# A change to a kernel

A Trainium2 kernel in raw Bass. Each change is traced through the code before it is run; then its result is given, and at the end why.

## The inputs

From the reference program:

~~~python
kernel_name = 'mk_flamingo_gated_d2_seqx_r2_d05e49'
~~~

The reference program's inputs, by name, type and shape:

~~~text
x: float32 [2, 2048, 512]
ctx_1024: float32 [2, 77, 512]
mask_BxS2_bf0: bool [2, 77]
g_xattn: float32 [2]
g_ffn: float32 [2]
L0_xattn_W: float32 [512, 512]
L0_xattn_b: float32 [512]
L0_ffn_w_up: float32 [2048, 512]
L0_ffn_w_down: float32 [512, 2048]
L1_xattn_Wq: float32 [512, 512]
L1_xattn_bq: float32 [512]
L1_xattn_Wkv: float32 [512, 1024]
L1_xattn_bkv: float32 [1024]
L1_xattn_Wout: float32 [512, 512]
L1_xattn_bout: float32 [512]
L1_ffn_gate_w: float32 [2048, 512]
L1_ffn_up_w: float32 [2048, 512]
L1_ffn_down_w: float32 [512, 2048]
L1_ffn_s_in: float32 [1]
L1_ffn_s_in_down: float32 [1]
~~~

## The kernel

This version passes the check below. Parts that the changes do not touch are left out, as marked.

~~~python
import numpy as np
import concourse.bass as bass
from concourse import mybir
from contextlib import ExitStack
F32, F16, BF16, F8 = mybir.dt.float32, mybir.dt.float16, mybir.dt.bfloat16, mybir.dt.float8e4
U8, U16, U32 = mybir.dt.uint8, mybir.dt.uint16, mybir.dt.uint32
ALU = mybir.AluOpType
ACT = mybir.ActivationFunctionType
AX = mybir.AxisListType
P = 128
B, S, D = 2, 2048, 512
M = 77
F = 2048
KD = D // P
KF = F // P
TILES = 4
T = TILES * P
GROUPS = B * S // T
HEADS, HD = 16, 32
HC = P // HD
NC = HEADS // HC
BLOCK = 16
PIECES = F * D // (P * F)
LN_EPS, RMS_EPS = 1e-5, 1e-8
FP4_MAX, FP8_MAX = 6.0, 448.0
SHRINK = 2.0 ** -14
ROUND8 = 1.5 * 2.0 ** 20
FP4_PIECES = [(n, i) for n in range(3) for i in range(PIECES)]
QUANT_PARTS = 5
# ... lines 30 to 36 stand in the diff
UPS_A = 8
UP_AT = {T2_AT + 2 + i: i for i in range(UPS_A)}
LAG_MX, LAG_S = 1, 5
LAG_V = LAG_S + 2
LAG_ON, LAG_OT, LAG_OTL, LAG_OUT, LAG_X3 = (LAG_V + i for i in (1, 2, 3, 4, 5))
VAR4_AT = NC + NC - 1 + LAG_X3 + 1
# ... lines 43 to 50 stand in the diff
TANH_UNITS = 4
GU_AT = {TILE_AT[t] + n: 4 * t + n for t in range(TILES) for n in range(4)}
QUANT_SLOTS = [TILE_AT[t] + 4 for t in range(TILES - 1)]
UPS_AT = {0: (8,), 1: (9,), 2: (10,), 3: (11,), 5: (12, 13, 14, 15)}
# ... lines 55 to 65 left out
SLOT_Q = TILE_AT[-1] + 4
SLOT_LOAD, SLOT_STORE0, STORE1_AT = 17, SLOT_Q, LATE_OUT + 1
SLOT_STATS1, SLOT_NORM1 = SLOT_Q, SLOT_Q + 2
X4_AT = {0: (0, 1), 1: (2,), 2: (3,), 3: (4,)}
LAST_QUANT_AT = {SLOT_Q: 0, SLOT_Q + 1: 1, SLOT_Q + 3: 2, SLOT_Q + 4: 3}
DOWN4_FIRST, DOWN4_LAST = {QUANT_SLOTS[1]: 0}, {QUANT_SLOTS[2]: 1, SLOT_Q: 2}
OUT4_AT = {TILE_AT[3] + 2: 1, SLOT_Q + NC: 2}
SLOTS = SLOT_Q + NC + 1
# ... lines 74 to 83 left out
def build(nc, x, ctx_t, ctx_n, mask, gates, s_in_r, w0, w0_t, b0_c, w_up_t, w_dn_t, wq, bq_c, wkv, bk_c, mask_t,
          bv_r, wout, bout_r, gate_w, up_w, down_w, out):
    with ExitStack() as ctx:
        def sb(name, shape, dt):
            return ctx.enter_context(nc.sbuf_tensor(name, shape, dt))
        w_up = sb("w_up", [P, KD, F], F8)
        w_dn = sb("w_dn", [P, KF, D], F8)
        w_gate = sb("w_gate", [P, KD, F], BF16)
        w_gup = sb("w_gup", [P, KD, F], BF16)
        w_down = sb("w_down", [P, KF, D], BF16)
        w_q = [sb(f"w_q{i}", [P, KD, D], F16) for i in range(2)]
# ... lines 95 to 101 stand in the diff
        mx = sb("mx", [P, 2, P], BF16)
        mask_u8, mcol = sb("mask_u8", [M, B], U8), sb("mcol", [M, B], F32)
        row_one = sb("row_one", [P, P], F16)
        crow = sb("crow", [P, B, M], F16)
        row_one_b = sb("row_one_b", [P, P], BF16)
        mrow = sb("mrow", [P, B, HC, M], BF16)
        borow = sb("borow", [P, D], F16)
# ... lines 109 to 115 left out
        bq, bk, b0 = cols("bq", KD), cols("bk", KD), cols("b0", KD)
# ... lines 117 to 125 left out
        xt = [sb(f"xt{i}", [P, KD, T], F16) for i in range(2)]
        region = sb("region", [P, 2 * KF * T], F16)
        half = KF * T
        def f16_at(at, *dims):
            return region[:, at:at + dims[0] * dims[1]].rearrange("p (a b) -> p a b", a=dims[0])
        hn = [f16_at(i * 2 * F, 2, F) for i in range(2)]
        ht = [f16_at(half + i * 2 * F, 2, F).rearrange("p a (f t) -> p a f t", f=KF) for i in range(2)]
        stage_w = region[:, :].bitcast(F32)
# ... lines 134 to 152 stand in the diff
               for i in range(2)]
        stats = sb("stats", [P, 2, TILES, 6], F32)
        mv = sb("mv", [P, 2, TILES, 2], F32)
        ve, rstd = sb("ve", [P, 2, TILES], F32), sb("rstd", [P, 2, TILES], F32)
        rn, nm1, rs1, rr1 = (cols(n, TILES) for n in ("rn", "nm1", "rs1", "rr1"))
        ms, rms, rr2 = (cols(n, TILES) for n in ("ms", "rms", "rr2"))
        ssq = sb("ssq", [P, TILES, CHUNKS], F32)
        ve2, sdev = sb("ve2", [P, 2, TILES], F32), sb("sdev", [P, 2, TILES], F32)
        nm3 = sb("nm3", [P, 2, MXR], F32)
        rr3 = cols("rr3", HEADS)
        hid = sb("hid", [P, F], F32)
        pair = sb("pair", [P, 2, F], F16)
# ... lines 165 to 168 left out
        th = sb("th", [P, 2, D], F32)
        NB = F // BLOCK
# ... lines 171 to 176 left out
        kept_w = [a[:, at:at + 2 * NW].bitcast(F32) for a, at in ((flat_down, 0), (flat_down, 2 * NW), (flat_hqt, 0))]
        scale_w = [a[:, at:at + 2 * NW] for a, at in ((flat_down, 4 * NW), (flat_down, 6 * NW), (flat_hqt, 2 * NW))]
# ... lines 179 to 181 left out
        ct = xb[:, 0:2, :].rearrange("p a d -> p (a d)")[:, 0:KD * B * M].rearrange("p (k n) -> p k n", k=KD)
        et = g32[:, :, :].rearrange("p a d -> p (a d)")[:, 0:KD * B * M].rearrange("p (k n) -> p k n", k=KD)
        mask_b = xqt_rows[0:1, 2, :].bitcast(U8)[:, 0:B * M].rearrange("p (b m) -> p b m", b=B)
        w0_s = stage_w[:, 0:2048].rearrange("p (k d) -> p k d", k=KD)
        w0t_s = stage_w[:, 2048:4096].rearrange("p (k d) -> p k d", k=KD)
        wkv_s = stage_w[:, 4096:8192].rearrange("p (k d) -> p k d", k=KD)
        spare_w = spare.rearrange("p (k d) -> p k d", k=KD)
# ... lines 189 to 201 stand in the diff
        ahead = dict(stored=per["stored"])
        sm = {n: ctx.enter_context(nc.semaphore("p_" + n)) for n in names}
        sg = {n: ctx.enter_context(nc.semaphore("g_" + n)) for n in per}
        def tile_at(n, lag):
            t, c = divmod(n - lag, NC)
            return t if c == NC - 1 and 0 <= t < TILES else None
# ... lines 208 to 212 left out
        def want_ht(eng, g, t):
            want(eng, ("ht_even", "ht_odd")[t % 2], g, 32 * (t // 2 + 1))
        def want(eng, name, g, k=None):
            eng.wait_ge(sg[name], g * per[name] + (per[name] if k is None else k) + ahead.get(name, 0))
        x_g_ap = x.rearrange("b (g t p) d -> g b p t d", t=TILES // B, p=P)
        out_g_ap = out.rearrange("b (g t p) d -> g b p t d", t=TILES // B, p=P)
        block = ctx.enter_context(nc.Block())
        @block.sync
        def _(sp):
            def load(dst, src, name):
                sp.dma_start(dst, src).then_inc(sm[name], 16)
            def load_x(g):
                for b in range(B):
                    sp.dma_start(xin[:, 2 * b:2 * b + 2, :], x_g_ap[g, b]).then_inc(sg["xin"], 16)
            def chunks(w, k):
                return w.rearrange("(k p) d -> p k d", k=k)
            def load_piece(dst, n, i, m):
                name = f"loaded_piece{m % 2}"
                w = (gate_w, up_w, down_w)[n]
                if n < 2:
                    load(dst.rearrange("p (c d) -> p c d", c=TILES),
                         w.rearrange("(c p) d -> p c d", p=P)[:, TILES * i:TILES * (i + 1), :], name)
                else:
                    load(dst, w[i * P:(i + 1) * P, :], name)
            load(ct.rearrange("p k (b m) -> p k b m", b=B), ctx_t.rearrange("(k p) b m -> p k b m", p=P), "loaded_w0t")
# ... lines 238 to 240 left out
            for dst, src in ((gate_in, gates), (s_in, s_in_r), (bq, bq_c), (bk, bk_c)):
                load(dst[:, :], src, "loaded_small")
            sp.sem_inc(sg["stored"], ahead["stored"])
# ... lines 244 to 250 left out
            load(spare.rearrange("p (k d) -> p k d", k=KD), chunks(wout, KD), "loaded_o")
            for i in range(2):
                load(stage_dn[i].rearrange("p (k d) -> p k d", k=KF // 2),
                     chunks(w_dn_t, KF)[:, i * KF // 2:(i + 1) * KF // 2, :], "loaded_dn")
            sp.wait_ge(sm["ctx_psum"], 3)
            load(stage_w.rearrange("p (k f) -> p k f", k=KD), chunks(w_up_t, KD), "loaded_up")
            load_x(0)
            sp.wait_ge(sm["split"], 1)
            for m, (n, i) in enumerate(FP4_PIECES):
                if m < 2:
                    sp.wait_ge(sm["ctx_done"], 2)
# ... lines 262 to 272 stand in the diff
                if n == 2:
                    sp.dma_start_transpose(w_down[:, :, i * P:(i + 1) * P], hq[:, :]).then_inc(sm["wt_done"], 16)
                else:
                    for t in range(TILES):
                        c = TILES * i + t
                        sp.dma_start_transpose((w_gate, w_gup)[n][:, :, c * P:(c + 1) * P],
                                               hq[:, t * D:(t + 1) * D]).then_inc(sm["wt_done"], 16)
            def turn_ht(g, t):
                done = ("ht_even", "ht_odd")[t % 2]
                for i, made in enumerate(("hh", "hl")):
                    want(sp, made, g, CHUNKS * (t + 1))
                    if t >= 2 and i == 0:
                        want(sp, "dn", g, t - 1)
                    sp.dma_start_transpose(ht[i][:, t % 2], hn[i][:, t % 2]).then_inc(sg[done], 16)
            for m, (n, i) in enumerate(FP4_PIECES):
                if m < 2:
                    sp.wait_ge(sm["wmax_part"], len(FP4_PIECES) - 1 + m)
                else:
                    sp.wait_ge(sm["piece_read"], m - 1)
                load_piece(piece_in[m % 2], n, i, m)
                if m >= 2:
                    turn(m - 2)
                if m in HT_AFTER:
# ... lines 296 to 312 stand in the diff
                    want(sp, "xqt", g, 16)
                sp.dma_start_transpose(xqt[:, 2 * h:2 * h + 2].rearrange("p t k c -> p (t k) c"),
                                       hq[:, 2 * h * D:2 * (h + 1) * D]).then_inc(sg["xqt"], 16)
            def turn_h(g, t):
                want(sp, "hq", g, t + 1)
                if t:
                    want(sp, "dn4", g, t)
                sp.dma_start_transpose(hqt[:, :, :], hq[:, :]).then_inc(sg["hqt"], 16)
            def turn_last(g, a):
                want(sp, "hq", g, TILES + a)
                want(sp, "gu", g)
                sp.dma_start_transpose(last_t[:, a * KF // 2:(a + 1) * KF // 2, :],
                                       hq[:, 2 * a * D:2 * (a + 1) * D]).then_inc(sm[f"last_turn{a}"], 16)
            def turns(g, g1):
                turn_x(g, 0)
                if g1 is not None:
                    turn_ht(g1, 0)
                    turn_ht(g1, 1)
                turn_x(g, 1)
                turn_h(g, 0)
                if g1 is not None:
                    turn_ht(g1, 2)
                    turn_ht(g1, 3)
# ... lines 336 to 342 stand in the diff
                        turn_last(g, a)
            for g in range(GROUPS):
                turns(g, g + 1 if g + 1 < GROUPS else None)
            want(sp, "stored", GROUPS - 1)
        @block.gpsimd
        def _(pool):
# ... lines 349 to 355 left out
            pool.wait_ge(sm["wout_hi"], 1)
            eng.tensor_tensor(w_o[1][:, :, :], spare_w, w_o[0][:, :, :], ALU.subtract).then_inc(sm["wout_lo"], 1)
            pool.wait_ge(sm["tern_part"], 2)
            eng.tensor_tensor(wsum[:, 1:2], wsum[:, 1:2], wsum[:, 2:3], ALU.add).then_inc(sm["pool_step"], 1)
            pool.wait_ge(sm["pool_step"], 4)
            for i in (1, 0):
                if i == 0:
                    pool.wait_ge(sm["tern_part"], 3)
                eng.partition_all_reduce(red[:, i:i + 1], wsum[:, i:i + 1], P, RADD).then_inc(sm["wsum_all"], 1)
# ... lines 365 to 367 left out
            def root1(g, a):
                want(pool, "var1", g, a + 1)
                ts = slice(2 * a, 2 * a + 2)
# ... lines 371 to 375 left out
            def low3(g, m):
                want(pool, "p3", g, m + 1)
                eng.tensor_tensor(pt3[1][0:M, m % 2, :], p32[0:M, m % 2, :], pt3[0][0:M, m % 2, :],
                                  ALU.subtract).then_inc(sg["p3l"], 1)
            def low(g, s):
                t, n = divmod(s, CHUNKS)
                ns = slice(n * D, (n + 1) * D)
                want(pool, "hh", g, s + 1)
                if t >= 2 and n == 0:
                    want_ht(pool, g, t - 2)
                eng.tensor_tensor(hn[1][:, t % 2, ns], g32[:, s % 2, :], hn[0][:, t % 2, ns],
                                  ALU.subtract).then_inc(sg["hl"], 1)
            def phase_a(g3, g1):
                for n in range(STEPS):
                    if g1 is not None and n == max(STATS1_AT):
                        root1(g1, 1)
                    if g1 is not None and n == VAR2_AT:
                        want(pool, "var2", g1)
                        eng.tensor_tensor(sdev[:, :, :], ve2[:, :, :], powers[:, :, :], ALU.pow).then_inc(sg["rstd2"], 1)
                    if g3 is not None and 0 <= n - LAG_S < TILES * NC:
# ... lines 396 to 398 left out
                    if g1 is not None and n in UP_AT:
                        low(g1, UP_AT[n])
            def phase_b(g, s4):
                if s4 is not None:
                    root4(s4, 1)
                for s in range(UPS_A, UP_SLOTS):
                    low(g, s)
                    if s + 1 in POOL_MS:
                        a = POOL_MS[s + 1]
                        want(pool, "ms", g, a + 1)
                        ts = slice(2 * a, 2 * a + 2)
                        eng.tensor_tensor(rms[:, ts], ms[:, ts], powers[:, 1, ts], ALU.pow).then_inc(sg["rms"], 1)
# ... lines 411 to 416 left out
            eng.partition_all_reduce(red[:, 2:5], wmax[:, :], P, RMAX).then_inc(sm["wsum_all"], 1)
# ... lines 418 to 425 left out
        def _(act):
# ... lines 427 to 429 left out
            act.wait_ge(sm["loaded_o"], 16)
            eng.activation(w_o[0][:, :, :], spare_w, ACT.Copy).then_inc(sm["wout_hi"], 1)
            dump = w_down[:, :, :].rearrange("p k d -> p (k d)")
            act.wait_ge(sm["loaded_dn"], 2 * 16)
            for i in range(2):
                eng.activation(dump[:, i * F * KD // 2:(i + 1) * F * KD // 2], stage_dn[i], ACT.Abs,
                               accum_out=wsum[:, 1 + i:2 + i]).then_inc(sm["tern_part"], 1)
            act.wait_ge(sm["loaded_up"], 16)
            act.wait_ge(sm["tern_part"], 2)
            eng.activation(dump, stage_w, ACT.Abs, accum_out=wsum[:, 0:1]).then_inc(sm["tern_part"], 1)
            def x_hi(stage, g, t):
                want(act, f"tr{stage}", g, t + 1)
                eng.activation(xt[0][:, :, t * P:(t + 1) * P],
                               state_bank(stage, t)[:, :].rearrange("p (k t) -> p k t", k=KD),
                               ACT.Copy).then_inc(sg[f"xh{stage}"], 1)
            def stage1(g, n):
                if (u := tile1_at(n, 1)) is not None:
                    x_hi(1, g, u)
                if (u := tile1_at(n, 3)) is not None:
                    want(act, "nm1", g, u + 1)
                    eng.activation(p1[:, u % 2, :], bank[u % 2][:, 0:M], ACT.Exp, bias=nm1[:, u:u + 1],
                                   accum_out=rs1[:, u:u + 1]).then_inc(sg["ex1"], 1)
                if (u := tile1_at(n, 4)) is not None:
                    want(act, "p1t", g, u + 1)
                    eng.activation(pt1[0][:, u % 2, :], bank[u % 2][0:M, P:2 * P], ACT.Copy).then_inc(sg["p1h"], 1)
# ... lines 455 to 457 left out
            def up(g, s):
# ... lines 459 to 462 left out
                elif g:
                    want(act, "ql", g - 1)
                eng.activation(g32[:, s % 2, :], bank[s % 2][:, :], ACT.Gelu).then_inc(sg["g32"], 1)
                if t >= 2 and n == 0:
                    want_ht(act, g, t - 2)
                eng.activation(hn[0][:, t % 2, n * D:(n + 1) * D], bank[s % 2][:, :], ACT.Gelu).then_inc(sg["hh"], 1)
                want(act, "g32", g, s + 1)
                eng.activation(sq[:, :], g32[:, s % 2, :], ACT.Square,
                               accum_out=ssq[:, t, n:n + 1]).then_inc(sg["sq"], 1)
            def tanh4(g, u):
# ... lines 473 to 475 left out
                eng.activation(th[:, u % 2, :], bank[4][:, :], ACT.Tanh, scale=half_cg[:, :]).then_inc(sg["th"], 1)
            def silu4(g, u):
                want(act, "gate", g, u + 1)
                if u >= 2:
                    want(act, "hid", g, u - 1)
                eng.activation(th[:, u % 2, :], bank[4][:, :], ACT.Silu, scale=cg[:, :]).then_inc(sg["th"], 1)
# ... lines 482 to 494 stand in the diff
                if m >= 2:
                    want(act, "p3l", g, m - 1)
                eng.activation(p32[0:M, m % 2, :], bank[6 + m % 2][0:M, :], ACT.Exp, bias=mcol[:, b:b + 1])
                if m >= 2:
                    want(act, "o3", g, m - 1)
                eng.activation(pt3[0][0:M, m % 2, :], bank[6 + m % 2][0:M, :], ACT.Exp,
                               bias=mcol[:, b:b + 1]).then_inc(sg["p3"], 1)
            def attend(g, n):
                t = tile_at(n, LAG_MX)
                if t is not None:
                    want(act, "nmt", g, t + 1)
                    eng.activation(mx[0:MXR, t % 2, :], bank[5][0:MXR, 0:P],
                                   ACT.Copy).then_inc(sg["mh"], 1)
                if 0 <= n - LAG_S < TILES * NC:
                    powers_of(g, n - LAG_S)
                t = tile_at(n, LAG_OT)
                if t is not None:
# ... lines 512 to 514 left out
                    eng.activation(ot[0], bank[3][:, :].rearrange("p (k t) -> p k t", k=KD),
                                   ACT.Copy).then_inc(sg["oth"], 1)
            def load_x(g):
                want(act, "x2", g - 1)
                for b in range(B):
# ... lines 520 to 523 left out
            def phase_a(g3, g1):
                for n in range(STEPS):
                    if g1 is not None:
                        stage1(g1, n)
# ... lines 528 to 531 left out
                    if g1 is not None and n in UP_AT:
                        up(g1, UP_AT[n])
            def phase_b(g, s4):
                for s in range(SLOTS):
# ... lines 536 to 540 left out
                        load_x(g + 1)
                    for t in T3_AT.get(s, ()):
                        x_hi(3, g, t)
                    if s == SLOT_STORE0 and s4 is not None:
# ... lines 545 to 551 stand in the diff
                phase_a(g, g + 1)
                phase_b(g + 1, g)
            g = GROUPS - 1
            phase_a(g, None)
            for u in range(4 * TILES):
                silu4(g, u)
            for b in range(B):
                store(g, b)
        @block.vector
        def _(dve):
            eng = nc.vector
            steps = [0]
            def done(ins):
                steps[0] += 1
                ins.then_inc(sm["dve_step"], 1)
            def settle():
                dve.wait_ge(sm["dve_step"], steps[0])
            def split(hi, lo, src):
# ... lines 570 to 576 stand in the diff
            settle()
            dve.wait_ge(sm["pool_const"], 1)
            for at in (0, HD):
                done(eng.tensor_copy(sel[at:at + HEADS, :], ident[at:at + HEADS, at:at + HEADS]))
            done(eng.memset(row_one[0:2, :], 1.0))
            done(eng.memset(row_one_b[0:1, :], 1.0))
# ... lines 583 to 585 left out
            dve.wait_ge(sm["ctx_psum"], 1)
            for c in range(KD):
                done(eng.tensor_scalar(et[:, c, :], bank[6 + c // 2][:, 256 * (c % 2):256 * (c % 2) + B * M],
                                       b0[:, c:c + 1], None, ALU.add))
            settle()
            eng.memset(th[0:1, 0, 0:1], 0.0).then_inc(sm["ctx_done"], 1)
            dve.wait_ge(sm["ctx_psum"], 2)
            for c in range(KD):
                src = bank[2 + c // 2][:, 256 * (c % 2):256 * (c % 2) + B * M].rearrange("p (b m) -> p b m", b=B)
                split(keys0[0][:, c], keys0[1][:, c], src)
            crow2 = bank[6][0:2, 0:B * M].rearrange("p (b m) -> p b m", b=B)
            hi2 = xqt_rows[0:2, 1, 0:B * M].bitcast(F16).rearrange("p (b m) -> p b m", b=B)
            split(hi2, crow[0:2], crow2)
            settle()
            done(eng.tensor_copy(crow[0:1], hi2[0:1]))
# ... lines 601 to 603 left out
            eng.tensor_tensor(w_q[1][:, :, :], hid_w, w_q[0][:, :, :], ALU.subtract).then_inc(sm["split"], 1)
# ... lines 605 to 607 left out
            for b in range(B):
                done(eng.tensor_scalar(sq[0:M, :], x3[0:M, b, :], tg[0:M, 0:1], None, ALU.mult))
                settle()
                split(vals0[0][:, b, :], vals0[1][:, b, :], sq[0:M, :])
                settle()
            split(xqt_rows[0:2, 0, :].bitcast(F16), borow[0:2, :], x3[0:2, 3, :])
            settle()
            done(eng.tensor_copy(borow[0:1, :], xqt_rows[0:1, 0, :].bitcast(F16)))
            for h in range(HC):
                done(eng.tensor_scalar(mrow[0:1, :, h, :], mask_b, -3e38, 10.0, ALU.mult, ALU.mult))
            settle()
# ... lines 619 to 630 stand in the diff
                settle()
                heads = sq[0:M, :].rearrange("p (h e) -> p h e", h=HEADS)
                split(vals1[:, b, :, 0:HD], vals1_lo[:, b, :].rearrange("p (h e) -> p h e", h=HEADS), heads)
                settle()
            eng.memset(th[0:1, 0, 0:1], 0.0).then_inc(sm["ctx_done"], 1)
            for n, i, w, name, stages in ((1, 1, w_dn, "loaded_dn", stage_dn), (2, 0, w_up, "loaded_up", [stage_w])):
                dve.wait_ge(sm[name], 16 * len(stages))
                dve.wait_ge(sm["wsum_all"], n)
                done(eng.tensor_scalar(thr[:, i:i + 1], red[:, i:i + 1], 0.5 / (F * D), None, ALU.mult))
                done(eng.tensor_scalar(nthr[:, i:i + 1], red[:, i:i + 1], -0.5 / (F * D), None, ALU.mult))
# ... lines 641 to 645 left out
                for h, src in enumerate(stages):
                    eng.scalar_tensor_tensor(w[:, h], src, thr[:, i:i + 1], w[:, h], ALU.is_gt, ALU.subtract,
                                             saturate=False).then_inc(sm["tern_done"], 1)
            dve.wait_ge(sm["tern_done"], 3)
            dve.wait_ge(sm["wout_lo"], 1)
            def tile_stats(stage, g, src, t):
                done(eng.bn_stats(stats[:, 1 if stage == 4 else 0, t, :], src[:, t, :]))
            def norm_stats(stage, g, tiles=range(TILES)):
                s = 1 if stage == 4 else 0
                ts = slice(tiles[0], tiles[-1] + 1)
# ... lines 656 to 659 left out
                dst = ve2[:, 0, ts] if stage == 2 else ve[:, s, ts]
# ... lines 661 to 663 left out
                eng.tensor_scalar(dst, mv[:, s, ts, 1], LN_EPS, None, ALU.add).then_inc(sg[f"var{stage}"], 1)
            def norm(stage, g, src, tiles=range(TILES)):
# ... lines 666 to 678 left out
                for t in tiles:
                    eng.tensor_scalar(xn[:, t, :], src[:, t, :], mv[:, 0, t, 0:1], scale[:, t:t + 1],
                                      ALU.subtract, ALU.mult).then_inc(sg[f"xn{stage}"], 1)
            def x_lo(stage, g, t):
                want(dve, f"xh{stage}", g, t + 1)
                sl = slice(t * P, (t + 1) * P)
                eng.tensor_tensor(xt[1][:, :, sl], state_bank(stage, t)[:, :].rearrange("p (k t) -> p k t", k=KD),
                                  xt[0][:, :, sl], ALU.subtract).then_inc(sg[f"xl{stage}"], 1)
# ... lines 687 to 691 left out
            def stage1(g, n):
# ... lines 693 to 705 left out
                if (u := tile1_at(n, 4)) is not None:
                    want(dve, "p1h", g, u + 1)
                    eng.tensor_tensor(pt1[1][:, u % 2, :], bank[u % 2][0:M, P:2 * P], pt1[0][:, u % 2, :],
                                      ALU.subtract).then_inc(sg["p1l"], 1)
# ... lines 710 to 725 left out
            def mean_square(g, a):
                ts = slice(2 * a, 2 * a + 2)
# ... lines 728 to 730 left out
                eng.tensor_scalar(ms[:, ts], ms[:, ts], 1.0 / F, None, ALU.mult).then_inc(sg["ms"], 1)
# ... lines 732 to 768 left out
            def quantise(src, scale, gain, parts, last, piece=None, tiles=range(TILES)):
# ... lines 770 to 799 left out
                if 4 in parts:
# ... lines 801 to 803 left out
                    eng.tensor_tensor(hq_pairs, pairs, wide, ALU.mult).then_inc(last, 1)
            def x4(g, a):
                want(dve, "rstd4", g, a + 1)
                for t in (2 * a, 2 * a + 1):
                    done(eng.tensor_scalar(xb[:, t, :], x3[:, t, :], mv[:, 1, t, 0:1], rstd[:, 1, t:t + 1],
                                           ALU.subtract, ALU.mult))
# ... lines 810 to 813 left out
            def hidden(g, u, buf=hid):
                n = u % 4
                want(dve, "th", g, u + 1)
                eng.scalar_tensor_tensor(th[:, u % 2, :], th[:, u % 2, :], 1.0, bank[4][:, :], ALU.add,
# ... lines 818 to 820 left out
                eng.tensor_tensor(buf[:, n * D:(n + 1) * D], th[:, u % 2, :], bank[5][:, :], ALU.mult).then_inc(sg["hid"], 1)
            def hidden_whole(g, u, buf=hid):
                n = u % 4
                want(dve, "th", g, u + 1)
                want(dve, "gu", g, u + 1)
                eng.tensor_tensor(buf[:, n * D:(n + 1) * D], th[:, u % 2, :], bank[5][:, :], ALU.mult).then_inc(sg["hid"], 1)
# ... lines 827 to 839 left out
            def prepare(m, q):
                n, i = FP4_PIECES[m]
                if q == PREPS[0][1]:
                    if i == 0:
                        block_scales(kept_w[n], th[:, 0, :], th[:, 1, :], kept_w[n], scale_w[n],
# ... lines 845 to 850 left out
            def row_max(g, n):
                t, c = divmod(n, NC)
                want(dve, "sc3", g, n + 1)
                if t >= 2 and c == 0:
                    want(dve, "nmt", g, t - 1)
                eng.tensor_reduce(nm3[:, t % 2, HC * c:HC * (c + 1)], bank[4][:, 0:HC * M].rearrange("p (h m) -> p h m", h=HC),
                                  AX.X, ALU.max, negate=True).then_inc(sg["nm3"], 1)
            def attend(g, n):
                m = n - LAG_ON
                if m % 2 == 1 and 0 <= m < TILES * NC:
                    t, a = divmod(m // 2, 2)
                    hs = slice(OA * a, OA * (a + 1))
                    want(dve, "o3", g, m + 1)
                    if t and a == 0:
                        want(dve, "ott", g, t)
                    src = o_parts[a].rearrange("p (h e) -> p h e", e=HE)
                    done(eng.reciprocal(rr3[:, hs], src[:, :, HD]))
# ... lines 868 to 874 stand in the diff
                    want(dve, "nm3", g, NC * (t + 1))
                    eng.tensor_copy(nm3[:, t % 2, HD:HD + HEADS], nm3[:, t % 2, 0:HEADS]).then_inc(sg["nmc"], 1)
                t = tile_at(n, LAG_MX)
                if t is not None:
                    want(dve, "mh", g, t + 1)
                    eng.tensor_tensor(mx[HD:HD + HEADS, t % 2, :], bank[5][HD:HD + HEADS, 0:P],
                                      mx[HD:HD + HEADS, t % 2, :], ALU.subtract).then_inc(sg["ml"], 1)
                t = tile_at(n, LAG_OTL)
                if t is not None:
                    want(dve, "oth", g, t + 1)
                    eng.tensor_tensor(ot[1], bank[3][:, :].rearrange("p (k t) -> p k t", k=KD), ot[0],
                                      ALU.subtract).then_inc(sg["otl"], 1)
# ... lines 887 to 901 left out
            def phase_a(g3, g1):
                for n in range(STEPS):
                    if g3 is not None:
                        attend(g3, n)
                    if g3 and n == LATE_QUANT:
                        quant4(g3 - 1, TILES - 1, (4,))
                    if g3 and n == LATE_OUT:
                        out4(g3 - 1, TILES - 1, 3)
                    if g1 is not None:
                        stage1(g1, n)
            def phase_b(g, s4):
                if s4 is not None:
                    norm_stats(4, s4, (2, 3))
                for s in range(SLOTS):
# ... lines 916 to 931 left out
                        (hidden if GU_AT[s] < TANH_UNITS else hidden_whole)(s4, GU_AT[s])
                    if s == SLOT_STATS1 and g + 1 < GROUPS:
                        stats1(g + 1)
# ... lines 935 to 944 stand in the diff
                        for m, q in PREP_AT.get(s, []):
                            prepare(m, q)
                    if s4 is not None:
# ... lines 948 to 979 left out
            dve.wait_ge(sm["wsum_all"], 3)
# ... lines 981 to 1044 left out
        def _(pe):
            mm, tr = nc.tensor.matmul, nc.tensor.transpose
            def product(out, pairs):
                for n, (lhs, rhs) in enumerate(pairs):
                    last = mm(out, lhs, rhs, start=(n == 0), stop=(n == len(pairs) - 1))
                return last
            pe.wait_ge(sm["loaded_w0t"], 2 * 16)
            for c in range(KD):
                cs = slice(c * P, (c + 1) * P)
                last = product(bank[6 + c // 2][:, 256 * (c % 2):256 * (c % 2) + B * M],
                               [(w0t_s[:, k, cs], ct[:, k, :]) for k in range(KD)])
            last.then_inc(sm["ctx_psum"], 1)
            pe.wait_ge(sm["loaded_w0"], 16)
            pe.wait_ge(sm["ctx_done"], 1)
# ... lines 1059 to 1061 left out
            product(bank[6][0:2, 0:B * M],
                    [(b0_two[:, k, :], et[:, k, :]) for k in range(KD)]).then_inc(sm["ctx_psum"], 1)
# ... lines 1064 to 1067 left out
            for b in range(B):
                last = product(bank[4 + b][0:M, :],
                               [(ct[:, k, b * M:(b + 1) * M], wkv_s[:, k, D:2 * D]) for k in range(KD)])
            last.then_inc(sm["ctx_psum"], 1)
            pe.wait_ge(sm["tern_done"], 3)
            def x_t(stage, g, t):
# ... lines 1074 to 1080 left out
                for k in range(KD):
                    last = tr(state_bank(stage, t)[:, k * P:(k + 1) * P], xn[:, t, k * P:(k + 1) * P], ident[:, :])
                last.then_inc(sg[f"tr{stage}"], 1)
            def stage1(g, n):
                if (u := tile1_at(n, 2)) is not None:
                    b = u // 2
                    want(pe, "xl1", g, u + 1)
                    sl = slice(u * P, (u + 1) * P)
                    product(bank[u % 2][:, 0:M],
# ... lines 1090 to 1092 left out
                            + [(row_one[:, :], crow[:, b, :])]).then_inc(sg["sc1"], 1)
# ... lines 1094 to 1108 left out
            def up(g, s, halves=(0, 1)):
# ... lines 1110 to 1118 left out
                ts = slice(t * P, (t + 1) * P)
                for h in halves:
                    for k in range(h * KD // 2, (h + 1) * KD // 2):
                        for i in range(2):
                            last = mm(bank[s % 2][:, :], xt[i][:, k, ts], w_up[:, k, n * D:(n + 1) * D],
                                      start=(k == 0 and i == 0), stop=(k == KD - 1 and i == 1))
                if 1 in halves:
                    last.then_inc(sg["up"], 1)
            def down(g, t, q, first, halves=(0, 1)):
                if q == 0 and 0 in halves:
                    want_ht(pe, g, t)
# ... lines 1130 to 1133 left out
                for f in [4 * q + 2 * h + j for h in halves for j in range(2)]:
                    for i in range(2):
                        last = mm(bank[2 + t % 2][:, :], ht[i][:, t % 2, f, :], w_dn[:, f, :],
                                  start=(f == 0 and i == 0), stop=(f == KF - 1 and i == 1))
                if q == 3 and 1 in halves:
                    last.then_inc(sg["dn"], 1)
            def gate_up(g, u):
                t, n = divmod(u, 4)
                ns = slice(n * D, (n + 1) * D)
                for i, (w, read) in enumerate(((w_gate, "hg"), (w_gup, "hid"))):
                    if u:
                        if read == "hg" and (g == GROUPS - 1 or u > TANH_UNITS):
                            want(pe, "th", g, u)
# ... lines 1147 to 1152 left out
                    last = product(bank[4 + i][:, :], [(xqt[:, t, k, :], w[:, k, ns]) for k in range(KD)])
                    last.then_inc(sg["gate" if i == 0 else "gu"], 1)
# ... lines 1155 to 1158 left out
            def late_down(g, q):
                if q == 0:
                    want(pe, "qh", g + 1)
                    want(pe, "hqt", g)
                for k in range(4 * q, 4 * q + 4):
                    last = mm(bank[3][:, :], hqt[:, k, :], w_down[:, k, :], start=(k == 0), stop=(k == KF - 1))
                if q == 3:
                    last.then_inc(sg["dn4"], 1)
            def query(g, c):
                if c >= 2:
                    want(pe, "qh", g, c - 1)
                else:
                    want(pe, "x2", g, c + 3)
                cs = slice(c * P, (c + 1) * P)
                product(bank[2 + c % 2][:, :],
                        [pr for k in range(KD) for pr in ((w_q[0][:, k, cs], xt[0][:, k, :]),
                                                          (w_q[0][:, k, cs], xt[1][:, k, :]),
                                                          (w_q[1][:, k, cs], xt[0][:, k, :]))]).then_inc(sg["qp"], 1)
# ... lines 1177 to 1193 stand in the diff
                if t >= 2:
                    want(pe, "on3", g, 2 * (t - 1))
                tr(bank[5][0:MXR, 0:P], nm3[:, t % 2, :], ident[:, :]).then_inc(sg["nmt"], 1)
            def shifted_scores(g, m):
                t, c = divmod(m, NC)
                b = t // 2
                if c == 0:
                    want(pe, "ml", g, t + 1)
                if m >= 2:
                    want(pe, "p3", g, m - 1)
                elif m == 1 and g:
# ... lines 1205 to 1212 stand in the diff
                t, c = divmod(m, NC)
                b = t // 2
                want(pe, "p3l", g, m + 1)
                if c % 2 == 0 and t:
                    want(pe, "on3", g, 2 * t - 1 + c // 2)
                part = o_parts[c // 2]
                for j in range(HC):
                    h = HC * c + j
                    at = HE * (h % OA)
                    p_hi, p_lo = (a[0:M, m % 2, j * P:(j + 1) * P] for a in pt3)
                    mm(part[:, at:at + HE], p_hi, vals1[:, b, h, :], start=True, stop=False)
                    mm(part[:, at:at + HD], p_hi, vals1_lo[:, b, h * HD:(h + 1) * HD], start=False, stop=False)
                    last = mm(part[:, at:at + HE], p_lo, vals1[:, b, h, :], start=False, stop=True)
                last.then_inc(sg["o3"], 1)
            def attend(g, n):
# ... lines 1228 to 1234 stand in the diff
                if 0 <= n - LAG_V < TILES * NC:
                    weigh(g, n - LAG_V)
                t = tile_at(n, LAG_OT)
                if t is not None:
# ... lines 1239 to 1243 left out
                    for k in range(KD):
                        last = tr(bank[3][:, k * P:(k + 1) * P], on3[:, k * P:(k + 1) * P], ident[:, :])
                    last.then_inc(sg["ott"], 1)
                t = tile_at(n, LAG_OUT)
                if t is not None:
                    want(pe, "otl", g, t + 1)
                    product(bank[3][:, :],
# ... lines 1251 to 1253 left out
                            + [(row_one[:, :], borow[:, :])]).then_inc(sg["out3"], 1)
            def phase_a(g3, g1):
                for n in range(STEPS):
                    if g3 is not None:
                        attend(g3, n)
                    if g1 is not None:
                        stage1(g1, n)
                    if g3 and n in LATE_DOWN:
                        late_down(g3 - 1, LATE_DOWN.index(n))
            def phase_b(g, s4):
                for s in range(SLOTS):
# ... lines 1265 to 1268 left out
                    for kind, k, halves in FILL_AT.get(s, ()):
                        if kind == "up":
                            up(g, k, halves)
                        else:
# ... lines 1273 to 1287 stand in the diff
                phase_a(g, g + 1)
                phase_b(g + 1, g)
            g = GROUPS - 1
            phase_a(g, None)
# ... lines 1292 to 1297 left out
            for k in range(KF):
                if k % (KF // 2) == 0:
                    pe.wait_ge(sm[f"last_turn{2 * k // KF}"], 16)
                last = mm(bank[7][:, :], last_t[:, k, :], w_down[:, k, :], start=(k == 0), stop=(k == KF - 1))
            last.then_inc(sg["dn4"], 1)
def kernel(x, ctx_1024, mask_BxS2_bf0, g_xattn, g_ffn, L0_xattn_W, L0_xattn_b, L0_ffn_w_up, L0_ffn_w_down,
# ... lines 1304 to 1307 left out
    def rows(a, n):
        return np.broadcast_to(a, (n,) + a.shape)
    def by_chunk(a):
        return a.reshape(KD, P).T
    ctx_1024 = np.asarray(ctx_1024)
    bkv = np.asarray(L1_xattn_bkv)
    arrays = dict(
        x=x, ctx_t=ctx_1024.transpose(2, 0, 1), ctx_n=ctx_1024.transpose(1, 0, 2),
        mask=np.asarray(mask_BxS2_bf0)[None], mask_t=np.asarray(mask_BxS2_bf0).T,
        gates=rows(np.concatenate([np.asarray(g_xattn), np.asarray(g_ffn)]), P),
        s_in_r=rows(np.concatenate([np.asarray(L1_ffn_s_in), np.asarray(L1_ffn_s_in_down)]), P),
        w0=L0_xattn_W, w0_t=np.asarray(L0_xattn_W).T, b0_c=by_chunk(np.asarray(L0_xattn_b)),
        w_up_t=np.asarray(L0_ffn_w_up).T, w_dn_t=np.asarray(L0_ffn_w_down).T,
        wq=L1_xattn_Wq, bq_c=by_chunk(np.asarray(L1_xattn_bq)),
        wkv=L1_xattn_Wkv, bk_c=by_chunk(bkv[:D]), bv_r=rows(bkv[D:], M),
        wout=L1_xattn_Wout, bout_r=rows(np.asarray(L1_xattn_bout), 2),
# ... lines 1324 to 1330 left out
    out = nc.dram_tensor("out_x", (B, S, D), F32, kind="ExternalOutput").ap()
    build(nc, **args, out=out)
    return run_bass_kernel_spmd(nc, [ins], core_ids=[0]).results[0]["out_x"]
~~~

## The check

Each version is built for the chip and then run in the instruction-level simulator with its race detector on. The run must end, and the outputs must be finite and agree with the reference within bounds. A version can fail by a data race, a semaphore race, a deadlock, NaN or inf, wrong values, a read of memory that it has not written, or a refusal by the build. The simulator fills memory that was never written with NaN and refuses most reads of bytes that still belong to an earlier tile. The race detector takes semaphore waits and drains, with what follows from them, as order. Queue order serves between TensorE's matmuls and transposes, except in the row-tile case below; on another engine it does not order a compute instruction's write after an earlier compute instruction's read, whatever the distance. It also counts as data races, when nothing orders them, two engines on one PSUM bank and 32-partition quadrant, reads included; two matmuls from different row tiles of one tiling mode into one bank and quadrant; and two Pool instructions in which different Q7 cores both read or both write the same 16 partitions, the cores being counted from each operand's start partition. A wait on an engine's compute instruction covers its earlier compute instructions. Most reads of SBUF or PSUM bytes last written under another tensor's name are refused, padding included.

## Change 1, to the kernel above

~~~diff
--- before.py
+++ after.py
@@ -30,7 +30,7 @@
 START1 = (0, 1, 6, 7)
 STATS1_AT = {2: (2,), 3: (3,)}
 NORM1_AT = 5
-LATE_QUANT, LATE_DOWN, LATE_OUT = 0, (3, 4, 5, 6), 7
+LATE_QUANT, LATE_DOWN, LATE_OUT = 2, (4, 5, 6, 7), 8
 VAR2_AT = START1[-1] + 7
 NORM2_AT = VAR2_AT + 2
 T2_AT = NORM2_AT + 1
@@ -43,8 +43,9 @@
 X4_STEPS = {VAR4_AT + 1: (0, 1), VAR4_AT + 2: (2,), VAR4_AT + 3: (3,), VAR4_AT + 4: (4,)}
 STEPS = TILES * NC + LAG_X3
 HE = HD + 1
+PAIR_ROWS = (slice(0, P // 2), slice(P // 2, P))
 OA = HEADS // 2
-MXR = 48
+MXR = 80
 CHUNKS = F // D
 UP_SLOTS = TILES * CHUNKS
 TILE_AT = (1, 6, 11, 16)
@@ -95,7 +96,7 @@
         w_o = [sb(f"w_o{i}", [P, KD, D], F16) for i in range(2)]
         keys0 = [sb(f"keys0{i}", [P, KD, B, M], F16) for i in range(2)]
         vals0 = [sb(f"vals0{i}", [M, B, D], F16) for i in range(2)]
-        kst = sb("kst", [3 * HD, HEADS, B * M], F16)
+        keys1 = sb("keys1", [P, 2, HEADS, B * M], F16)
         vals1 = sb("vals1", [M, B, HEADS, HE], F16)
         vals1_lo = sb("vals1_lo", [M, B, D], F16)
         sel = sb("sel", [P, HEADS], BF16)
@@ -134,19 +135,16 @@
         stage_dn = [w[:, :, :].rearrange("p k f -> p (k f)").bitcast(F32) for w in (w_gate, w_gup)]
         def f32_at(at, n):
             return region[:, at:at + 2 * n].bitcast(F32)
-        qt = [region[:, i * 2 * F:i * 2 * F + F].rearrange("p (c t) -> p c t", c=NC) for i in range(2)]
-        p32 = f32_at(F, 2 * HC * P).rearrange("p (r n) -> p r n", r=2)
+        qt = region[:, 0:2 * F].rearrange("p (q t) -> p q t", q=2 * NC)
+        p32 = f32_at(2 * F, 2 * HC * P).rearrange("p (r n) -> p r n", r=2)
         pt3 = [region[:, 3 * F + i * 2 * HC * P:3 * F + (i + 1) * 2 * HC * P].rearrange("p (r n) -> p r n", r=2)
                for i in range(2)]
         xn = f32_at(half, TILES * D).rearrange("p (t d) -> p t d", t=TILES)
         on3 = f32_at(2 * half - 4 * D, D)
         ot = [region[:, 2 * half - (2 - i) * D:2 * half - (1 - i) * D].rearrange("p (k t) -> p k t", k=KD)
               for i in range(2)]
-        qs = sb("qs", [3 * HD, HEADS, T], F16)
         g32 = sb("g32", [P, 2, T], F32)
         q32 = g32
-        k_stage = [g32[:, :, :].rearrange("p a d -> p (a d)").bitcast(F16)[:, i * NC * B * M:(i + 1) * NC * B * M]
-                   .rearrange("p (c n) -> p c n", c=NC) for i in range(2)]
         sq = sb("sq", [P, T], F32)
         p1 = sq[:, 0:2 * M].rearrange("p (t m) -> p t m", t=2)
         pt1 = [sq[0:M, 2 * M + i * P:2 * M + (i + 1) * P].bitcast(F16).rearrange("p (r t) -> p r t", r=2)
@@ -189,13 +187,13 @@
         hid_w = hid[:, :].rearrange("p (k d) -> p k d", k=KD)
         bank = [ctx.enter_context(nc.psum_tensor(f"bank{i}", [P, D], F32)) for i in range(8)]
         names = ("pool_step pool_const dve_step loaded_small loaded_w0 loaded_w0t loaded_b0 loaded_kv loaded_q "
-                 "loaded_o loaded_up loaded_dn loaded_piece0 loaded_piece1 split wout_hi wout_lo ctx_psum ctx_done stacked_k tern_part tern_done wsum_all "
+                 "loaded_o loaded_up loaded_dn loaded_piece0 loaded_piece1 split wout_hi wout_lo ctx_psum ctx_done keys_hi keys_both tern_part tern_done wsum_all "
                  "wmax_part wmax_all piece_read piece_codes wt_done last_turn0 last_turn1 tanh_done").split()
         per = dict(xin=32, var1=2, var2=1, var3=1, var4=2, rstd1=2, rstd2=1, rstd3=1, rstd4=2,
                    xn1=4, xn2=4, xn3=4, tr1=4, tr2=4, tr3=4, xh1=4, xh2=4, xh3=4, xl1=4, xl2=4, xl3=4,
                    sc1=4, nm1=4, ex1=4, p1t=4, p1h=4, p1l=4, o1=4, x1=4,
                    up=16, g32=16, hh=16, hl=16, sq=16, ms=2, rms=2, ht_even=64, ht_odd=64, dn=4, x2=4,
-                   qp=4, q32=4, qh=4, ql=4, stacked0=192, stacked1=192, sc3=16, nm3=16, nmc=4, nmt=4, mh=4, ml=4,
+                   qp=4, q32=4, qh=4, ql=8, sc3=16, nm3=16, nmc=4, nmt=4, mh=4, ml=4,
                    s3=16, p3=16, p3l=16, o3=16, on3=8, ott=4, oth=4, otl=4, out3=4, x3=4,
                    xq=2, xqt=32, gu=16, th=16, gate=16, hg=TANH_UNITS, hid=16, hq=4, hqt=64, dn4=4,
                    out4=4, stored=32)
@@ -262,11 +260,6 @@
                 else:
                     sp.wait_ge(sm["wmax_part"], m - 1)
                 load_piece(piece_in[m % 2], n, i, m)
-                if m == 1:
-                    for r in range(3):
-                        for j in range(HC):
-                            sp.dma_start(kst[HD * r:HD * (r + 1), :, :].rearrange("p (c j) n -> p c j n", j=HC)[:, :, j, :],
-                                         k_stage[r % 2][HD * j:HD * (j + 1)]).then_inc(sm["stacked_k"], 16)
             def turn(m):
                 n, i = FP4_PIECES[m]
                 sp.wait_ge(sm["piece_codes"], m + 1)
@@ -296,17 +289,6 @@
                     turn_ht(0, HT_AFTER[m])
             for m in (-2, -1):
                 turn(len(FP4_PIECES) + m)
-            def stack_q(g):
-                want_ht(sp, g, 2)
-                want_ht(sp, g, 3)
-                for a in range(2):
-                    cs = slice(2 * a, 2 * a + 2)
-                    for r, made, i in ((0, "qh", 0), (1, "qh", 0), (2, "ql", 1)):
-                        want(sp, made, g, 2 * a + 2)
-                        for j in range(HC):
-                            dst = qs[HD * r:HD * (r + 1), :, :].rearrange("p (c j) t -> p c j t", j=HC)[:, cs, j, :]
-                            sp.dma_start(dst, qt[i][HD * j:HD * (j + 1), cs, :]).then_inc(sg[f"stacked{a}"], 16)
-            stack_q(0)
             def turn_x(g, h):
                 want(sp, "xq", g, h + 1)
                 if h:
@@ -336,7 +318,6 @@
                 turn_h(g, 1)
                 turn_h(g, 2)
                 if g1 is not None:
-                    stack_q(g1)
                     turn_h(g, 3)
                 else:
                     for a in range(2):
@@ -482,13 +463,16 @@
             def query(g, c):
                 want(act, "qp", g, c + 1)
                 if c >= 2:
-                    want(act, "ql", g, c - 1)
+                    want(act, "ql", g, 2 * (c - 1))
                 else:
                     want(act, "hl", g)
                 eng.activation(q32[:, c % 2, :], bank[2 + c % 2][:, :], ACT.Identity,
                                bias=bq[:, c:c + 1]).then_inc(sg["q32"], 1)
-                eng.activation(qt[0][:, c, :], bank[2 + c % 2][:, :], ACT.Identity,
-                               bias=bq[:, c:c + 1]).then_inc(sg["qh"], 1)
+                for i in range(2):
+                    rows = PAIR_ROWS[i]
+                    last = eng.activation(qt[rows, 2 * c + i, :], bank[2 + c % 2][rows, :], ACT.Identity,
+                                          bias=bq[rows, c:c + 1])
+                last.then_inc(sg["qh"], 1)
             def powers_of(g, m):
                 b = m // NC // 2
                 want(act, "s3", g, m + 1)
@@ -545,7 +529,12 @@
                         store(s4, 0)
                     if SLOT_Q <= s < SLOT_Q + NC:
                         query(g, s - SLOT_Q)
-            act.wait_ge(sm["stacked_k"], 3 * HC * 16)
+            for h in range(HEADS):
+                j = h % HC
+                act.wait_ge(sm["keys_hi"], h // HC + 1)
+                here, there = (slice(HD * n, HD * (n + 1)) for n in (j, (j + HC // 2) % HC))
+                last = eng.activation(keys1[there, 0, h, :], keys1[here, 0, h, :], ACT.Copy)
+            last.then_inc(sm["keys_both"], 1)
             phase_a(None, 0)
             phase_b(0, None)
             for g in range(GROUPS - 1):
@@ -570,7 +559,7 @@
                 done(eng.tensor_copy(hi, src))
                 settle()
                 done(eng.tensor_tensor(lo, src, hi, ALU.subtract))
-            for a in (row_one, crow, borow, mrow, row_one_b, sel, mx, nm3):
+            for a in (row_one, crow, borow, keys1, mrow, row_one_b, sel, mx, nm3):
                 done(eng.memset(a[:], 0.0))
             done(eng.memset(ones[:, :], 1.0))
             done(eng.memset(vals1[:], 1.0))
@@ -619,12 +608,19 @@
             dve.wait_ge(sm["ctx_psum"], 3)
             dve.wait_ge(sm["loaded_small"], 4 * 16)
             kt = th[:, 1, 0:B * M]
-            k_hi, k_lo = k_stage
             for c in range(NC):
                 done(eng.tensor_scalar(kt, bank[c // 2][:, 256 * (c % 2):256 * (c % 2) + B * M], bk[:, c:c + 1], HD ** -0.5,
                                        ALU.add, ALU.mult))
                 settle()
-                split(k_stage[0][:, c, :], k_stage[1][:, c, :], kt)
+                for j in range(HC):
+                    rows = slice(HD * j, HD * (j + 1))
+                    done(eng.tensor_copy(keys1[rows, 0, HC * c + j, :], kt[rows]))
+                settle()
+                eng.memset(th[0:1, 0, 0:1], 0.0).then_inc(sm["keys_hi"], 1)
+                for j in range(HC):
+                    rows = slice(HD * j, HD * (j + 1))
+                    done(eng.tensor_tensor(keys1[rows, 1, HC * c + j, :], kt[rows], keys1[rows, 0, HC * c + j, :],
+                                           ALU.subtract))
                 settle()
             for b in range(B):
                 done(eng.tensor_tensor(sq[0:M, :], bank[4 + b][0:M, :], x3[0:M, 2, :], ALU.add))
@@ -868,7 +864,7 @@
                     settle()
                     eng.tensor_tensor(on3.rearrange("p (h e) -> p h e", h=HEADS)[:, hs], src[:, :, 0:HD],
                                       rr3[:, hs].unsqueeze(2).to_broadcast([P, OA, HD]), ALU.mult).then_inc(sg["on3"], 1)
-                if n < TILES * NC:
+                if 2 <= n < TILES * NC:
                     row_max(g, n)
                 t = tile_at(n, 0)
                 if t is not None:
@@ -935,10 +931,15 @@
                     if SLOT_Q < s <= SLOT_Q + NC:
                         c = s - SLOT_Q - 1
                         want(dve, "qh", g, c + 1)
-                        eng.tensor_tensor(qt[1][:, c, :], q32[:, c % 2, :], qt[0][:, c, :],
-                                          ALU.subtract).then_inc(sg["ql"], 1)
+                        for i in range(2):
+                            here, there = PAIR_ROWS[i], PAIR_ROWS[1 - i]
+                            eng.tensor_tensor(qt[there, 2 * c + i, :], q32[here, c % 2, :], qt[here, 2 * c + i, :],
+                                              ALU.subtract).then_inc(sg["ql"], 1)
                     if s == SLOT_NORM1 and g + 1 < GROUPS:
                         norm(1, g + 1, xin, (0, 1))
+                    if s == SLOT_Q + NC - 1:
+                        row_max(g, 0)
+                        row_max(g, 1)
                     if s4 is None:
                         if s in SLOT_MS:
                             mean_square(g, SLOT_MS[s])
@@ -1177,17 +1178,19 @@
             def scores(g, n):
                 t, c = divmod(n, NC)
                 b = t // 2
-                if t == 0 and c % 2 == 0:
-                    want(pe, f"stacked{c // 2}", g)
+                if t == 0:
+                    want(pe, "ql", g, 2 * (c + 1))
                 if n == 0 and g:
                     want(pe, "hid", g - 1)
                 if n:
                     want(pe, "nm3", g, n)
-                at = bank[4]
+                at, ms = bank[4], slice(b * M, (b + 1) * M)
                 mm(at[:, 0:HC * M], row_one_b[:, :], mrow[:, b].rearrange("p h m -> p (h m)"), start=True, stop=False)
-                for j in range(HC):
-                    last = mm(at[:, j * M:(j + 1) * M], qs[:, HC * c + j, t * P:(t + 1) * P],
-                              kst[:, HC * c + j, b * M:(b + 1) * M], start=False, stop=(j == HC - 1))
+                for i in range(2):
+                    h = HC * c + 2 * i
+                    for r in range(2):
+                        last = mm(at[:, 2 * i * M:2 * (i + 1) * M], qt[:, 2 * c + i, t * P:(t + 1) * P],
+                                  keys1[:, r, h:h + 2, ms], start=False, stop=(i == 1 and r == 1))
                 last.then_inc(sg["sc3"], 1)
             def turn_max(g, t):
                 want(pe, "nmc", g, t + 1)
@@ -1205,8 +1208,9 @@
                     want(pe, "out4", g - 1, TILES - 1)
                 for j in range(HC):
                     h = HC * c + j
+                    q = qt[:, 2 * c + j // 2, t * P:(t + 1) * P]
                     last = product(bank[6 + m % 2][0:M, j * P:(j + 1) * P],
-                                   [(kst[:, h, b * M:(b + 1) * M], qs[:, h, t * P:(t + 1) * P]),
+                                   [(keys1[:, 0, h, b * M:(b + 1) * M], q), (keys1[:, 1, h, b * M:(b + 1) * M], q),
                                     (sel[0:MXR, h:h + 1].to_broadcast([MXR, M]), mx[0:MXR, t % 2, :])])
                 last.then_inc(sg["s3"], 1)
             def weigh(g, m):
@@ -1228,7 +1232,7 @@
                 t = tile_at(n, LAG_MX)
                 if t is not None:
                     turn_max(g, t)
-                if n < TILES * NC:
+                if 2 <= n < TILES * NC:
                     scores(g, n)
                 if 0 <= n - LAG_S < TILES * NC:
                     shifted_scores(g, n - LAG_S)
@@ -1273,15 +1277,19 @@
                             down(g, *divmod(k, 4), s4 is None, halves)
                     for t in T3_AT.get(s, ()):
                         x_t(3, g, t)
+                    if s == SLOT_Q + NC - 1:
+                        scores(g, 0)
                     if SLOT_Q <= s < SLOT_Q + NC:
                         if s == SLOT_Q:
                             want(pe, "xl3", g)
                         query(g, s - SLOT_Q)
+                    if s == SLOT_Q + NC - 1:
+                        scores(g, 1)
                     if s4 is not None and s in DOWN4_LAST:
                         down4(s4, DOWN4_LAST[s])
             phase_a(None, 0)
             phase_b(0, None)
-            pe.wait_ge(sm["stacked_k"], 3 * HC * 16)
+            pe.wait_ge(sm["keys_both"], 1)
             pe.wait_ge(sm["piece_codes"], len(FP4_PIECES))
             pe.wait_ge(sm["wt_done"], WT_DONE)
             for g in range(GROUPS - 1):
~~~

### Trace

1. Hunks in order.
- `LATE_QUANT`, `LATE_DOWN`, `LATE_OUT` move to 2, (4..7), 8; `STORE1_AT` becomes 9; `bank[3]`, `hqt`, `dn4`.
- `PAIR_ROWS` is new; `MXR` goes 48→80; `nm3`, `mx`, `sel`, `bank[5]`.
- `kst` is replaced by `keys1` [128, 2, 16, 154] F16.
- `qt` becomes `region[0:4096]` as [8, 512]; `p32` moves to element 4096; `qs` and `k_stage` go.
- Semaphores: `keys_hi` and `keys_both` replace `stacked_k`; `ql` is 8 per group; `stacked0/1` go.
- SP loses the `kst` DMAs and `stack_q` with its two calls.
- ACT `query` writes `qt` in halves; 16 ACT copies inside `keys1`.
- DVE: memset of `keys1`; hi and lo key writes; `row_max` 0 and 1 move to `phase_b`; lo halves of `qt`.
- PE: `scores` and `shifted_scores` read `qt` and `keys1`; `scores` 0 and 1 move to `phase_b`; the wait on `keys_both` stands after `phase_b(0, None)`.

2. Constants. NC = 4, HC = 4, `SLOT_Q` = 16 + 4 = 20, `SLOTS` = 25, so `SLOT_Q + NC - 1` = 23. GROUPS = 8, B*M = 154.

3. Layout. `qt` takes elements 0..4095. `p32` = `f32_at(4096, 1024)` takes 4096..6143. `pt3` takes 6144..8191. These are disjoint. `hn[0]` is 0..4095 and `hn[1]` is 4096..8191. Space: `keys1` adds 2·16·154·2 = 9856 B; `kst` frees 4928 B and `qs` 16384 B; `nm3` and its growth are 256 B. The total shrinks.

4. Do the values come out right? For chunk c, `qt[:, 2c]` has hi of heads j=0,1 on rows 0..63 and lo on rows 64..127. `qt[:, 2c+1]` has hi of j=2,3 on rows 64..127 and lo on rows 0..63. For head h with j = h%4, `keys1[:, 0, h]` has k_hi on rows 32j and, after the ACT copy, on rows 32·((j+2)%4). `keys1[:, 1, h]` has k_lo on rows 32j only; the memset zeroes the rest. For j=2: hi q sits on 64..95, its lo on 0..31, and `there` = rows 0..31. The sum is hi·hi + lo·hi + hi·lo, the same three terms as the old stack. The data path is sound provided the copies have landed.

5. Operands. The DVE subtract reads `q32[here]` and `qt[here]`, both starting in the same quadrant, and writes 64 rows to the other half. The ACT copy reads 32 rows from one quadrant and writes another. The Trainium skill does not say whether these shifted outputs are refused; a build refusal stays a small open possibility. `MXR` = 80 makes the `sel`/`mx` matmul 80 rows, and rows 48..79 of `sel`, `nm3` are zero from the memset loop; `mx[0:80]` is written from `bank[5][0:80]`, which the transpose fills.

6. Counts. `keys_hi` gets 4 increments, one per c, each after `settle()`; ACT waits 1,1,1,1,2,…,4. `ql` gets 2 per chunk, 8 per group, matching `ql=8`. ACT's wait for c=2 is `2*(2-1)` = 2, covering both reads of `q32[:, 0]`; c=3 waits 4. PE's `scores` waits 2, 4, 6, 8 for c = 0..3. `sc3` and `nm3` keep 16: two in `phase_b`, 14 in `attend`. All agree.

7. Deadlock at slot 23? PE issues `scores(g,0)`, `query(g,3)`, `scores(g,1)`. `scores(g,0)` needs `ql` ≥ 2, made by DVE at s=21. `scores(g,1)` needs `ql` ≥ 4 (DVE s=22) and `nm3` ≥ 1. DVE at s=23 first waits `qh` ≥ 3 (ACT `query(g,2)`, needing PE's `query(g,2)` from s=22), then runs `row_max(g,0)` on `sc3` ≥ 1. No cycle forms. `want(pe, "hid", g-1)` needs units 0..15 at slots up to 19, all earlier on DVE, and it also frees `bank[4]` from the gate reads.

8. Are the ACT copies ordered against DVE? The copy for chunk c writes `keys1[there, 0, h]` while DVE reads `keys1[rows, 0, h]` and writes plane 1. These are different partitions or planes. The memset of `keys1` precedes a `settle()` that precedes `keys_hi`. That pair closes.

9. Are the ACT copies ordered against PE's first read? The copies increment only `keys_both`, on `last`. In the old code the first `scores` call was in `phase_a(0, 1)`, after the wait on the stacked keys. Now `phase_b(0, None)` runs slot 23 without any `s4` condition, so `scores(0,0)` and `scores(0,1)` read `keys1[:, 0, 0:8]` before `pe.wait_ge(sm["keys_both"], 1)`. A direct wait is missing, so a chain is needed. ACT issues the 16 copies before its `phase_a(None, 0)`. `scores(0,0)` waits on `ql` ≥ 2; DVE's increment follows `want(dve, "qh", 0, 1)`; `qh` is carried by an ACT activation issued after the copies. A wait on an engine's compute instruction covers its earlier compute instructions, so the copies are ordered before the read. The DVE plane-1 writes are earlier DVE instructions than the `ql` increment and are covered alike.

10. The waits lost with `stack_q`: `want_ht(sp, g, 2)`, `want_ht(sp, g, 3)`, and `qh`/`ql`. The `want_ht` pair held the DMAs back from overlapping SP's transposes of `hn`. Do the `qt` writes over `hn[0]` follow those transposes' reads? ACT `query` waits `qp`; PE's `query` for c=0 waits `xl3` whole and `x2` ≥ 3; stage-3 state follows `down(g, 3, …)`, which has `want_ht(pe, g, t)` at q=0. All `ht` DMAs are thus complete. `p32` now lies in `hn[1]` and is written later still.

11. New reader of `region`: PE now reads `qt` directly until `shifted_scores(g, 15)` at step n = 15 + 5 = 20, where before only DMAs read it early. In the same `phase_a(g, g+1)`, ACT `up(g+1, 0)` writes `hn[0][:, 0, 0:512]`, which is `qt[:, 0]`. `VAR2_AT` = 14, `T2_AT` = 17, so `UP_AT` starts at n = 19. `qt[:, 0:2]` is last read at m=12, n=17. On ACT at n=19, `powers_of(g,14)` has waited `s3` ≥ 15, or ≥ 14 if `attend` follows `up`; either covers m=12. `up(g+1,1)` at n=20 writes `qt[:, 1]`, also covered. s=2 at n=21 writes `qt[:, 2]` (m=13), and s=4..7 at n=23..26 write `qt[:, 4..7]` after `s3` ≥ 16. Unshifted `scores` reads come earlier on PE.

12. Pool `low(g+1, 0)` at n=19 writes `hn[1][:, 0, 0:512]` = elements 4096..4607, partitions 0..127. That is half of `p32[:, 0]` (4096..5119), still in use. `powers_of(g,14)` writes `p32[0:M, 0]` at n=19, and Pool `low3(g,14)` reads it at n=19, issued before `low` on Pool. `low` waits only `hh` ≥ 1 of g+1 and has t=0. `hh` comes from ACT, whose printed waits cover `p3l` ≥ 13 only (in `powers_of(14)`). So nothing printed orders `low3(14)`'s read before `low(0)`'s write, and Pool queue order does not count. In the old layout that range held `qt[1]`, and `p32` at 2048.. met `hn[0]` tile 1 only from n=23. Lines 396-398 and 459-462 are left out; a wait for this overlap had no purpose there. `low(2)` at n=21 hits `p32[:, 1]` against `low3(15)`; `hh` ≥ 3 there does not follow `p3l` ≥ 16 either.

13. The shifted `LATE_DOWN` and `LATE_OUT` steps use `bank[3]`; `late_down` keeps its `qh` wait, the attend transpose into `bank[3]` comes at n = 3 + 9 = 12, and its waits are left out.

14. Weighing. Counts, values and the `keys1` order close. The write-after-read on `p32` by Pool `low(1,0)` against `low3(0,14)` is unordered on every schedule in the first `phase_a(0, 1)`. The version is expected to fail with a data race.

Verdict before the run: it fails with a data race (chance of passing: 10 in 100).

### Result

The version failed with a data race.

~~~text
RaceCondition: Single-core race (core 0)
WRITE(region) without proper synchronization with prior op READ(region) which is Pool instruction #58, but this WRITE is only synchronized with Pool instructions through #56.
Prior Instruction I-548 :  PL TensorTensor wait:S[g_p3]>=15 out=[dt.float16@region_set+7168:[[16384, 77], [1, 512]]] in=[dt.float32@region_set+2048:[[8192, 77], [1, 512]], dt.float16@region_set+6144:[[16384, 77], [1, 512]]] op=AluOpType.subtract  update:S[g_p3l]++1
Current Instruction I-550 :  PL TensorTensor wait:S[g_hh]>=17 out=[dt.float16@region_set+4096:[[16384, 128], [1, 512]]] in=[dt.float32@g32_set:[[1024, 128], [1, 512]], dt.float16@region_set:[[16384, 128], [1, 512]]] op=AluOpType.subtract  update:S[g_hl]++1
~~~

## Trying a fix

Step 12 found this: I-548 is `low3(0, 14)`, Pool #58, and I-550 is `low(1, 0)`, covered through #56 only. A repair must make `low` wait for `p3l`: 15 for tile 0's first two chunks, 16 for the next two, which meet `low3(0, 15)`.

~~~diff
--- before.py
+++ after.py
@@ -363,4 +363,6 @@
                 ns = slice(n * D, (n + 1) * D)
                 want(pool, "hh", g, s + 1)
+                if g and t == 0:
+                    want(pool, "p3l", g - 1, TILES * NC - 1 + n // 2)
                 if t >= 2 and n == 0:
                     want_ht(pool, g, t - 2)
~~~

The waits count completions of Pool's own earlier `low3` instructions: number 14 is issued before `low(1, 0)`, as the message shows, and number 15 one step later, before `low(1, 2)` at n = 21. So no cycle forms and no count or space changes. Chunks 4 to 7 meet `pt3` exactly as before the change. The remaining risk is a second fault in later groups, in the moved `LATE_*` steps or the left-out lines. Chance of passing: 82 in 100.

The patched version passed the check.

The run confirms that the forecast held: the check passes and no later fault shows. The patched version was not run on a chip. The patch removes the reported race by real order and keeps the new layout, but `low3(g - 1, 14)` can no longer overlap `low(g, 0)`, nor `low3(g - 1, 15)` overlap `low(g, 2)`. The wait need not stand in `low`, as the text before the patch has it: any chain of waits that puts the completion of `low3` before the write serves, and so would a place for `p32` that `hn[1]` does not cover. The 16 wait was not tested alone. The timing of `low3(0, 15)` one step later rests on left-out lines 396 to 398.

## Why change 1 failed

The deciding rule is the check's: outside TensorE, queue order does not order a compute instruction's write after an earlier compute instruction's read. Before the change `p32` lay at 2048..4095, outside `hn[1]`, and 4096..6143 held `qt[1]`, whose readers, the DMAs of `stack_q`, `scores` had waited for by its third call in each group.

Likely only the checker objects: both accesses start at partition 0, so one Q7 core serves each partition in both, and the Trainium skill ("GPSIMD Engine Reference") has a core start the next instruction after finishing its share of the last. Not run on a chip.

The trace in hindsight. The forecast was right, and step 12 decided it. Step 3 is false at "`nm3` and its growth are 256 B": `nm3` takes 2·80·4 = 640 B, and only the growth is 256 B. Step 5 is false where it speaks of rows 48..79 of `nm3`: `nm3` is `[P, 2, MXR]`, so these are columns, which become rows only in the transpose into `bank[5]`. Step 11 is false at "before only DMAs read it early": DVE's subtract read `qt[0]` as well. The second race of step 12, `low(2)` against `low3(15)`, was not reported; the patched version orders that pair too. The build accepted the shifted outputs doubted in step 5, and the patched version keeps the `keys1` chain of step 9 and the `LATE_*` steps of step 13. Steps 10, 12 and 13 rested partly on left-out lines.

To carry over. When a change moves a view inside a shared buffer such as `region`, list every other view over the new range and compare the step of its first write with the moved view's last read, and the moved view's first write with the other's last read. Where both accesses are by compute instructions on one engine other than TensorE, the check still needs order for the write after the read: a drain, or a chain of semaphore waits that starts at the reading instruction or a later compute instruction of that engine.
